# A change to a kernel

A Trainium2 kernel in raw Bass. Each change is traced through the code before it is run; then its result is given, and at the end why.

## The inputs

From the reference program:

~~~python
kernel_name = 'mk_gnn_resnorm_d2_gnn_r32_d7b6f4'
~~~

The reference program's inputs, by name, type and shape:

~~~text
x: float32 [3125, 64]
src: int32 [100000]
dst: int32 [100000]
edge_attr_16: float32 [100000, 16]
L0_gnn_W_att: float32 [64, 16]
L0_gnn_W_i: float32 [64, 64]
L0_gnn_b_i: float32 [64]
L0_gnn_W_j: float32 [64, 64]
L0_gnn_b_j: float32 [64]
L0_gnn_W_v: float32 [64, 64]
L0_gnn_b_v: float32 [64]
L0_gnn_res_dense_W: float32 [3, 64, 64]
L0_gnn_res_dense_b: float32 [3, 64]
L0_gnn_res_res_W: float32 [3, 64, 64]
L0_gnn_res_res_b: float32 [3, 64]
L0_gnn_gate: float32 [64]
L1_gnn_l1_wq: float32 [64, 128]
L1_gnn_l1_bq: float32 [128]
L1_gnn_l1_wk: float32 [64, 128]
L1_gnn_l1_bk: float32 [128]
L1_gnn_l1_wv: float32 [64, 128]
L1_gnn_l1_bv: float32 [128]
L1_gnn_l1_ws: float32 [64, 64]
L1_gnn_l1_bs: float32 [64]
L1_gnn_l2_wq: float32 [64, 128]
L1_gnn_l2_bq: float32 [128]
L1_gnn_l2_wk: float32 [64, 128]
L1_gnn_l2_bk: float32 [128]
L1_gnn_l2_wv: float32 [64, 128]
L1_gnn_l2_bv: float32 [128]
L1_gnn_l2_ws: float32 [64, 64]
L1_gnn_l2_bs: float32 [64]
~~~

## The kernel

This version passes the check below. Parts that the changes do not touch are left out, as marked.

~~~python
from contextlib import ExitStack
import concourse.bass as bass
from concourse import mybir
N = 3125
E = 100000
F = 64
R = 16
P = 125
NT = N // P
G = 8
EP = 128
EJ = -(-E // (EP * 2 * G)) * 2 * G
NG = EJ // G
# ... lines 14 to 17 left out
HALF = (NT + 1) // 2
HC = HALF * P
LC = HC // 5
CH = 7
LOADS = 2 * 7 + 2
BLK = 4
MW = 112
D = BLK * MW
ND = CH * D
# ... lines 27 to 29 left out
SLOTS = 28
# ... lines 31 to 48 left out
assert SLOTS == NT + LEAD and EARLY + 7 == JPP == NT - 4 and NT + JLEAD == EARLY
assert ND >= N and D <= 512 and MW <= P
FILLS = 50
# ... lines 52 to 57 stand in the diff
PIECES = 3
BEHIND = 4
KC = N // 2
KEY0 = KC * (ND + 1)
EARLIER = 2 * ROUND * EP
# ... lines 63 to 65 left out
HEADS = 2
EXP_LN_SET = 6
ATT = CH * NT
def build(nc, x, src, dst, edge_attr, W_att, W_i, b_i, W_j, b_j, W_v, b_v, rd_W, rd_b, rr_W, rr_b, gate,
          wq1, bq1, wk1, bk1, wv1, bv1, ws1, bs1, wq2, bq2, wk2, bk2, wv2, bv2, ws2, bs2, out):
    f32 = mybir.dt.float32
    f16 = mybir.dt.float16
    bf16 = mybir.dt.bfloat16
    i32 = mybir.dt.int32
    ALU = mybir.AluOpType
    ACT = mybir.ActivationFunctionType
    AX = mybir.AxisListType.X
# ... lines 78 to 83 stand in the diff
    with ctx:
        ctx.enter_context(nc.allow_non_contiguous_dma(reason="short bias columns"))
        def sb(name, cols, dt=f32):
            return ctx.enter_context(nc.sbuf_tensor(name, [128, cols], dt))
        sems = {}
        def sem(name):
            if name not in sems:
                sems[name] = ctx.enter_context(nc.semaphore(name))
            return sems[name]
        T = sb("scores", SLOTS * HEADS * D)
        XH = sb("nodes_and_gaps", QN * D + ON * F)
        X1t, Ht = XH[:, 0:QN * D], XH[:, QN * D:QN * D + ON * F]
        SKt = sb("dense_weights", 9 * 128)
        hTt = sb("h_features", ND)
        qTt = sb("q_features", ND)
        kTt = sb("k_features", ND)
        Vt = sb("v_nodes", NT * HEADS * F)
        Rt = sb("running_max", HEADS * D)
        MBt = sb("max_of_targets", HEADS * D)
        CL = sb("counts_and_logs", CBUFS * QN * D)
        WL = sb("layer_weights", 128 + 128 + 128 + 64)
# ... lines 105 to 115 stand in the diff
        X = CL[0:P, 2000:2000 + (NT + 1) * F].rearrange("p (j h f) -> p j h f", h=2, f=F)
        X1 = X1t[0:P, 0:NT * F].rearrange("p (t f) -> p t f", f=F)
        H = Ht[0:P, 0:NT * F].rearrange("p (t f) -> p t f", f=F)
        BD = grid(SKt, 9, 0, 128)
        BDraw = grid(T, 9, 0, 128)
        xT2 = CL[:, 4600:4600 + HC]
        M = kTt[:, 0:HC]
        Z = qTt[:, 0:HC]
        LG = Vt[:, 0:HC]
        XA = hTt[:, 0:HC]
        XJ = T[:, 1200:1200 + HC]
        XJn = grid(T, NT + 1, 3000, F, P)
# ... lines 128 to 132 left out
        def taken(n):
            o = take(n)
            return T[:, o:o + n]
        def taken16(n, dt):
            return taken((n + 1) // 2).bitcast(dt)
        gx = [X1t[:, u * G * F:(u + 1) * G * F] for u in range(2)]
        f8 = [taken(G * R), taken(G * R)]
        fT = taken(EP)
# ... lines 141 to 147 stand in the diff
        WattT = T[0:R, o:o + F]
        iota_i = taken(LOW).bitcast(i32)
        iota_h = taken16(LOW, f16)
        msg, left = (Ht[:, u * G * F:(u + 1) * G * F] for u in range(2))
        pieces = taken16(PIECES * G * F, bf16).rearrange("p (i c) -> p i c", i=PIECES)
        onehot = taken16(G * LOW, bf16).rearrange("p (s c) -> p s c", s=G)
        spread = taken16(G * PIECES * HI * F, bf16).rearrange("p (s i h f) -> p s i h f", s=G, i=PIECES, h=HI)
        src_i = taken(EJ).bitcast(i32)
        dst_o = take(EJ)
        dst_i = T[:, dst_o:dst_o + EJ].bitcast(i32)
        hi_all, lo_all, key_all, trash_all = (taken(EJ) for _ in range(4))
# ... lines 159 to 165 stand in the diff
        def col(n):
            sc[0] += n
            assert sc[0] <= 192
            return small[:, sc[0] - n:sc[0]]
        moved, weight, los, keyc = (col(G) for _ in range(4))
        hi_is = col(HI * G).rearrange("p (k s) -> p k s", k=HI)
        hi_k = col(HI * G).rearrange("p (k s) -> p k s", k=HI)
        dcur = [col(G).bitcast(i32) for _ in range(2)]
        cidx = [col(G).bitcast(i32) for _ in range(2)]
# ... lines 175 to 181 stand in the diff
        RM, MB = (t[0:P, :].rearrange("p (h d) -> p h d", h=HEADS) for t in (Rt, MBt))
        RP = PS[0:P, 6:8, 0:D]
        C5 = [CL[0:P, r * QN * D:(r + 1) * QN * D].rearrange("p (t d) -> p t d", t=QN) for r in range(CBUFS)]
        qT, kT = qTt[:, :], kTt[:, :]
        V = Vt[0:P, :].rearrange("p (t h c) -> p t h c", t=NT, h=HEADS)
# ... lines 187 to 195 left out
        lnsq = grid(T, NT, 10000, F, P)
        osum, ovar = T[0:MW, 9000:9000 + ON], T[0:MW, 9100:9100 + ON]
        osq = grid(T, ON, 10000, F, MW)
# ... lines 199 to 233 left out
        AO, DEN = PS[:, 4, 0:D], PS[:, 5, 0:D]
# ... lines 235 to 243 left out
        def edge_parts(a):
            cut = LONGS * (SHORT + 1)
            return [(slice(0, LONGS), SHORT + 1, a[0:cut]), (slice(LONGS, EP), SHORT, a[cut:E])]
        def load_features(eng, g, u):
            for q, width, rows in edge_parts(edge_attr):
                v = rows.rearrange("(p j) r -> p (j r)", p=q.stop - q.start)
                n = G * R
# ... lines 251 to 256 stand in the diff
            for i, w in enumerate((W_i, W_j, W_v)):
                eng.dma_start(BDraw[q, i, q], w).then_inc(sem("weights_loaded"), 16)
            for i, w in ((3, rd_W), (6, rr_W)):
                eng.dma_start(BDraw[q, i:i + 3, q], w.rearrange("k g f -> g k f")).then_inc(sem("weights_loaded"), 16)
            for i, b in enumerate((b_i, b_j, b_v, gate)):
                eng.dma_start(BC[q, i:i + 1], b.rearrange("(f o) -> f o", o=1)).then_inc(sem("weights_loaded"), 16)
            for i, b in ((4, rd_b), (7, rr_b)):
                eng.dma_start(BC[q, i:i + 3], b.rearrange("k f -> f k")).then_inc(sem("weights_loaded"), 16)
        block = ctx.enter_context(nc.Block())
        @block.sync
        def _(sp):
# ... lines 268 to 273 left out
            for a, dest in ((src, src_i), (dst, dst_i)):
# ... lines 275 to 285 left out
            for l, (wq, bq, wk, bk, wv, bv, ws, bs) in enumerate(layers):
# ... lines 287 to 290 left out
                sp.dma_start(BR[:, 128 * l:128 * l + 128], bv.rearrange("(o f) -> o f", o=1).to_broadcast([128, 128])).then_inc(sem("layer_weights"), 16)
            sp.dma_start(BC[F:128, 16:17], layers[0][7].rearrange("(f o) -> f o", o=1)).then_inc(sem("layer_weights"), 16)
            sp.dma_start(BR[:, 256:320], layers[1][7].rearrange("(o f) -> o f", o=1).to_broadcast([128, F])).then_inc(sem("layer_weights"), 16)
            sp.wait_ge(sem("count_added"), 16 * EJ)
# ... lines 295 to 323 left out
        def _(pool):
            nc.gpsimd.memset(BDraw, 0.0).then_inc(sem("bd_zeroed"), 1)
            nc.gpsimd.iota(src_i[:, SHORT:EJ], pattern=[[0, EJ - SHORT]], base=N, channel_multiplier=0).then_inc(sem("edges_padded"), 1)
            nc.gpsimd.memset(T[:, dst_o + SHORT:dst_o + EJ], 0.0).then_inc(sem("edges_padded"), 1)
            nc.gpsimd.memset(ident[:, :], 0.0).then_inc(sem("ident_zeroed"), 1)
            pool.wait_ge(sem("ident_zeroed"), 1)
            nc.gpsimd.affine_select(out=ident[:, :], in_=ident[:, :], compare_op=ALU.not_equal, fill=1.0, base=0,
                                    pattern=[[-1, 128]], channel_multiplier=1).then_inc(sem("ident_ready"), 1)
            nc.gpsimd.memset(Wblk, 0.0).then_inc(sem("wblk_zeroed"), 1)
            nc.gpsimd.memset(cfill, EMPTY).then_inc(sem("fills_set"), 1)
            nc.gpsimd.iota(iota_i, pattern=[[1, LOW]], base=0, channel_multiplier=0).then_inc(sem("iota_set"), 1)
            nc.gpsimd.memset(low, float(EARLIER)).then_inc(sem("low_set"), 1)
            pool.wait_ge(sem("low_set"), 1)
# ... lines 337 to 342 stand in the diff
                pool.indirect_dma_start(gx[u][:, s * F:(s + 1) * F], None, xj_dram,
                                        bass.IndirectOffsetOnAxis(ap=dcur[u][:, s:s + 1], axis=0)
                                        ).then_inc(sem(f"gathered{u}"), 16)
            def scatter(h, s, index, value):
                if s % ROUND == 0:
                    pool.wait_ge(sem("count_added"), 16 * G * h + 16 * s)
                    settled()
                pool.indirect_dma_start(cnt_dram, bass.IndirectOffsetOnAxis(ap=index[:, s:s + 1], axis=0),
                                        value[:, s:s + 1], None, compute_op=ALU.add
                                        ).then_inc(sem("count_added"), 16)
            def group(g, u, scatters):
# ... lines 354 to 356 left out
                settled()
                for s in range(0, G, ROUND):
                    if scatters:
# ... lines 360 to 366 stand in the diff
            pool.wait_ge(sem("counts_cleared"), 16 * FILLS)
            with pool.Fori(BEHIND // 2, NG // 2) as k:
                for u in range(2):
                    group(2 * k + u, u, True)
            pool.wait_ge(sem("indexed"), 2 * NG)
            for h in range(NG - BEHIND, NG):
                for s in range(G):
                    scatter(h, s, cidx_all[:, h * G:(h + 1) * G], cnt_all[:, h * G:(h + 1) * G])
            def normalize(g):
                pool.wait_ge(sem("sums_out"), 2 * (g + 1))
                pool.wait_ge(sem("sums_inverted"), 2 * (g + 1))
                nc.gpsimd.tensor_tensor(AOn, AOn, DN, ALU.mult).then_inc(sem("normalized"), 1)
            def take_gap(k):
                if k in POOLED:
                    pool.wait_ge(sem("gaps_ready"), POOLED.index(k) + 1)
                    nc.gpsimd.tensor_tensor(C5[k % CBUFS], C5[k % CBUFS], G5[POOLED.index(k) % 2], ALU.subtract).then_inc(sem("gap_taken"), 1)
# ... lines 383 to 385 left out
            for g in range(2 * CH):
                pool.wait_ge(sem("max_spread"), g + 1)
                for i in range(NT):
# ... lines 389 to 395 left out
                    if not by_vector(g, i):
                        t = Ts[:, (g * NT + i) % SLOTS]
                        nc.gpsimd.tensor_tensor(t, t, MB, ALU.subtract).then_inc(sem("shifted"), 1)
# ... lines 399 to 401 left out
                if g == JOIN - 1:
                    normalize(g)
                    for b in range(7):
# ... lines 405 to 407 left out
                        nc.gpsimd.tensor_tensor(v, v, BR[0:P, 128:256].unsqueeze(1).to_broadcast([P, n, 128]), ALU.add).then_inc(sem("v_biased"), 1)
            normalize(LAST)
        @block.scalar
        def _(act):
# ... lines 412 to 432 left out
            nc.scalar.activation(xT2[:, 0:1500].rearrange("p (a b) -> p a b", a=3), pairs[0], ACT.Copy).then_inc(sem("xT_copied"), 1)
            nc.scalar.activation(xT2[:, 1500:HC].rearrange("p (a b) -> p a b", a=1), pairs[1], ACT.Copy).then_inc(sem("xT_copied"), 1)
# ... lines 435 to 438 left out
            nc.scalar.activation(BD[:, 0:8, :].rearrange("p (a b) c -> p a (b c)", a=2), PS[:, 4:6, :], ACT.Copy).then_inc(sem("bd_ready"), 1)
            nc.scalar.activation(BD[:, 8, :], PS[:, 6, 0:128], ACT.Copy).then_inc(sem("bd_ready"), 1)
            act.wait_ge(sem("watt_in_psum"), 1)
            nc.scalar.activation(WattT, PS[0:R, 7, 0:F], ACT.Copy).then_inc(sem("wattT_copied"), 1)
# ... lines 443 to 445 left out
            for h in range(2):
                nc.scalar.activation(XJn[:, HALF * h:HALF * h + 12, :].rearrange("p (a b) f -> p a b f", a=3),
                                     PS[0:P, 0:3, :].rearrange("p a (b h f) -> p a b h f", h=2, f=F)[:, :, :, h, :],
# ... lines 449 to 454 stand in the diff
            act.wait_ge(sem("wattT_copied"), 1)
            for j in range(G):
# ... lines 457 to 462 stand in the diff
                nc.scalar.activation(fT, PS[:, 7, 0:EP], ACT.Copy).then_inc(sem("fT_copied"), 1)
            def edge_group(g, last):
                act.wait_ge(sem("messages"), g + 1)
                nc.scalar.activation(pieces[:, 0, :], msg, ACT.Copy).then_inc(sem("piece1"), 1)
                act.wait_ge(sem("left1"), g + 1)
# ... lines 468 to 484 stand in the diff
                for a in range(5):
                    n = 5 * k + a
# ... lines 487 to 497 left out
            for h in range(2):
                nc.scalar.activation(H[:, HALF * h:HALF * h + 12, :].rearrange("p (a b) f -> p a b f", a=3),
                                     PS[0:P, 0:3, :].rearrange("p a (b h f) -> p a b h f", h=2, f=F)[:, :, :, h, :],
                                     ACT.Copy).then_inc(sem("y_nodes"), 1)
            nc.scalar.activation(H[:, 12, :], PS[0:P, 3, 0:F], ACT.Copy).then_inc(sem("y_nodes"), 1)
# ... lines 503 to 528 left out
            def copy_v(b):
                n = min(4, NT - 4 * b)
                act.wait_ge(sem("v_in_psum"), 7 + b + 1)
                nc.scalar.activation(V[:, 4 * b:4 * b + n].rearrange("p t h c -> p t (h c)"),
                                     PS[0:P, 4 + b % 2, 0:n * 128].rearrange("p (t c) -> p t c", t=n), ACT.Copy).then_inc(sem("v_copied"), 1)
            def spread(g):
# ... lines 535 to 560 left out
            for g in range(2 * CH + 1):
# ... lines 562 to 595 left out
                if g <= LAST:
                    spread(g)
# ... lines 598 to 604 left out
        def _(dve):
            ssp_n, lin_n = [0], [0]
            def ssp(z, dest):
                ssp_n[0] += 1
                dve.wait_ge(sem("ssp_ln"), ssp_n[0])
                nc.vector.scalar_tensor_tensor(dest, z, 0.0, LG, ALU.max, ALU.add).then_inc(sem("ssp_done"), 1)
            chain = [0]
            def link(ins):
                chain[0] += 1
                ins.then_inc(sem("vector_chain"), 1)
                dve.wait_ge(sem("vector_chain"), chain[0])
            nc.vector.memset(BC[:, 17:18], GAP_BIAS).then_inc(sem("sum_bias_set"), 1)
# ... lines 617 to 625 stand in the diff
            link(nc.vector.tensor_copy(trash, trash_i))
            dve.wait_ge(sem("iota_set"), 1)
            nc.vector.tensor_copy(iota_h, iota_i).then_inc(sem("iota_ready"), 1)
            dve.wait_ge(sem("low_ready"), 1)
# ... lines 630 to 637 stand in the diff
                nc.vector.scalar_tensor_tensor(key_all, srcf_all, float(ND), dstf_all, ALU.mult, ALU.add).then_inc(sem("vector_chain"), 1)
                chain[0] += 1
                link(nc.vector.tensor_scalar(hi_all, srcf_all, float(LO), None, ALU.is_ge))
# ... lines 641 to 650 stand in the diff
                if not first:
                    dve.wait_ge(sem("count_added"), 16 * G * (h - 1))
# ... lines 653 to 707 stand in the diff
            prepare_edges()
            for u in range(2):
# ... lines 710 to 726 stand in the diff
                for u in range(2):
                    edge_group(2 * k + u, u, k, counts=False)
            for u in range(2):
                edge_group(NG - 2 + u, u, NG // 2 - 1, last=True, end=u == 1)
            dve.wait_ge(sem("tile_summed"), G * NG)
            nc.vector.memset(AGG[:, HALF - 1, 1, :], 0.0).then_inc(sem("pad_zeroed"), 1)
            copies = 0
            for b in range(HI):
                for h in range(2):
                    his = [k for k in range(HI) if (HI * k + b >= HALF) == h]
                    j = HI * his[0] + b - HALF * h
                    nc.vector.tensor_copy(AGG[:, j:j + HI * (len(his) - 1) + 1:HI, h, :], sums[b][:, his[0]:his[-1] + 1, :]
# ... lines 739 to 744 left out
            nc.vector.tensor_tensor(M[:, 0:1500].rearrange("p (a b) -> p a b", a=3), M[:, 0:1500].rearrange("p (a b) -> p a b", a=3),
                                    pairs[0], ALU.add).then_inc(sem("m_part"), 1)
            nc.vector.tensor_tensor(M[:, 1500:HC], M[:, 1500:HC], PS[:, 3, 0:P], ALU.add).then_inc(sem("m_part"), 1)
            dve.wait_ge(sem("m_part"), 2)
            dve.sem_inc(sem("m_updated"), 1)
            for k in range(3):
# ... lines 751 to 754 left out
                for a in range(5):
                    dve.wait_ge(sem("block_ln"), 5 * k + a + 1)
                    nc.vector.scalar_tensor_tensor(cols(XA, a), cols(Z, a), 0.0, cols(LG, a), ALU.max, ALU.add).then_inc(sem("block_ssp"), 1)
# ... lines 758 to 761 left out
            for a in range(5):
                dve.wait_ge(sem("block_ln"), 15 + a + 1)
                nc.vector.scalar_tensor_tensor(cols(XA, a), cols(M, a), 0.0, cols(LG, a), ALU.max, ALU.add).then_inc(sem("block_ssp"), 1)
# ... lines 765 to 895 left out
        def _(pe):
            lin_n = [0]
            def lin(w, v):
                pe.wait_ge(sem("lin_used"), lin_n[0])
                lin_n[0] += 1
                for a in range(5):
                    ins = nc.tensor.matmul(PS[:, a, 0:LC], BD[:, w, :], v[:, a * LC:(a + 1) * LC], start=True, stop=True)
                ins.then_inc(sem("lin_done"), 1)
            pe.wait_ge(sem("ident_ready"), 1)
            pe.wait_ge(sem("x_loaded"), 64)
            pe.wait_ge(sem("pad_zeroed"), 1)
            def to_features(a, name):
                for j in range(HALF):
                    ins = nc.tensor.transpose(block_at[j], a[:, j, :, :].rearrange("p h f -> p (h f)"), ident[0:P, 0:P])
                ins.then_inc(sem(name), 1)
            def to_nodes(a, name):
                for j in range(HALF):
                    ins = nc.tensor.transpose(node_at[j], a[:, j * P:(j + 1) * P], ident[:, :])
                ins.then_inc(sem(name), 1)
            to_features(X, "x_blocks")
            pe.wait_ge(sem("weights_loaded"), 16 * 22)
            for i in range(9):
                ins = nc.tensor.transpose(PS[:, 4 + i // 4, (i % 4) * 128:(i % 4 + 1) * 128], BDraw[:, i, :], ident[:, :])
            ins.then_inc(sem("bd_in_psum"), 1)
            pe.wait_ge(sem("watt_loaded"), 16)
            nc.tensor.transpose(PS[0:R, 7, 0:F], Watt, ident[0:F, 0:F]).then_inc(sem("watt_in_psum"), 1)
            pe.wait_ge(sem("bd_ready"), 2)
            pe.wait_ge(sem("ssp_done"), 1)
            lin(1, XA)
            pe.wait_ge(sem("ssp_done"), 2)
# ... lines 926 to 942 stand in the diff
                nc.tensor.transpose(PS[:, 7, 0:EP], f8[u], ident[:, :]).then_inc(sem("fT_in_psum"), 1)
            def filters(g):
# ... lines 945 to 950 stand in the diff
                for b in range(HI):
                    for i in range(PIECES):
                        ins = nc.tensor.matmul(PS[:, b, 0:HI * F], onehot[:, s, b * P:b * P + 128], spread[:, s, i].rearrange("p h f -> p (h f)"),
                                               start=first and s == 0 and i == 0, stop=False, skip_group_check=True)
                ins.then_inc(sem("tile_summed"), 1)
            def edge_group(g, u, k, first, last):
                for s in range(G):
# ... lines 958 to 974 stand in the diff
                for u in range(2):
                    edge_group(2 * k + u, u, k, False, False)
            for u in range(2):
                edge_group(NG - 2 + u, u, NG // 2 - 1, False, u == 1)
# ... lines 979 to 996 left out
            for b in range(7):
                n = min(4, NT - 4 * b)
                for t in range(n):
                    ins = nc.tensor.transpose(PS[0:F, b, t * P:(t + 1) * P], X1[:, 4 * b + t, :], ident[0:P, 0:P])
                ins.then_inc(sem("h_block"), 1)
# ... lines 1002 to 1008 left out
            for b in range(7):
                if b >= 2:
                    pe.wait_ge(sem("v_copied"), b - 1)
                for t in range(4 * b, min(4 * b + 4, NT)):
                    ins = nc.tensor.matmul(PS[0:P, 6 + b % 2, t % 4 * 128:(t % 4 + 1) * 128], h_(0, t * P, P), wv_(0), start=True, stop=True)
                ins.then_inc(sem("v_in_psum"), 1)
# ... lines 1015 to 1022 left out
            def next_v(b):
                if b >= 2:
                    pe.wait_ge(sem("v_copied"), 7 + b - 1)
                for t in range(4 * b, min(4 * b + 4, NT)):
                    to = PS[0:P, 4 + b % 2, t % 4 * 128:(t % 4 + 1) * 128]
                    ins = nc.tensor.matmul(to, h_(1, t * P, P), wv_(1), start=True, stop=True)
                ins.then_inc(sem("v_in_psum"), 1)
            def scores(g, i):
# ... lines 1031 to 1037 left out
                for h in range(HEADS):
                    q = slice(F * h, F * h + F)
                    ins = nc.tensor.matmul(score_slot[slot_of(g, i)][:, h, :], kT[q, i * P:(i + 1) * P], qT[q, c * D:(c + 1) * D], start=True, stop=True)
                ins.then_inc(sem("scores_in_psum"), 1)
            def move_max(g):
                pe.wait_ge(sem("max_run"), (g + 1) * (NT - 1))
                for q in range(BLK * HEADS):
                    ins = nc.tensor.transpose(PS[0:MW, 6 + q // BLK, q % BLK * P:(q % BLK + 1) * P], Rt[0:P, q * MW:(q + 1) * MW], ident[0:P, 0:P])
                ins.then_inc(sem("max_moved"), 1)
            def spread_max(g):
                pe.wait_ge(sem("max_ready"), g + 1)
                for q in range(BLK * HEADS):
                    ins = nc.tensor.matmul(PS[0:P, 6 + q // BLK, q % BLK * MW:(q % BLK + 1) * MW], mrow[:, q:q + 1].to_broadcast([MW, P]),
                                           ident[0:MW, 0:MW], start=True, stop=True)
                ins.then_inc(sem("max_in_psum"), 1)
            def weighted(g, i):
# ... lines 1054 to 1064 left out
                for e in range(i - i % 2, i + 1):
                    for h in range(HEADS):
                        q = 2 * (e % 2) + h
                        ins = nc.tensor.matmul(DEN[32 * q:32 * q + 32, :], ones, Ts[:, (n - i + e) % SLOTS, h, :],
# ... lines 1069 to 1073 left out
            def project(g):
# ... lines 1075 to 1081 left out
                for q in range(BLK):
                    to, a = PS[0:MW, part_bank, q * F:(q + 1) * F], c * D + q * MW
                    nc.tensor.matmul(to, AOn[:, q * MW:(q + 1) * MW], halves, start=True, stop=False)
                    ins = nc.tensor.matmul(to, hTt[:, a:a + MW], skip_and_ws, start=False, stop=True)
# ... lines 1086 to 1175 left out
~~~

## The check

Each version is built for the chip and then run in the instruction-level simulator with its race detector on. The run must end, and the outputs must be finite and agree with the reference within bounds. A version can fail by a data race, a semaphore race, a deadlock, NaN or inf, wrong values, a read of memory that it has not written, or a refusal by the build. The simulator fills memory that was never written with NaN and refuses most reads of bytes that still belong to an earlier tile.

## Change 1, to the kernel above

~~~diff
--- before.py
+++ after.py
@@ -52,6 +52,9 @@
 EARLY_FILLS = 8
 ROUND = 4
 FILL = -(-(N * ND + ROUND * EP) // (128 * FILLS))
+FETCHED = (G - 1,)
+NF = len(FETCHED)
+KB = 112
 HI = 5
 LO = N // HI
 LOW = LO + 7
@@ -78,6 +81,8 @@
     layers = [(wq1, bq1, wk1, bk1, wv1, bv1, ws1, bs1), (wq2, bq2, wk2, bk2, wv2, bv2, ws2, bs2)]
     xj_dram = nc.dram_tensor("xj_rows", [N, F], f32, kind="Internal").ap()
     cnt_dram = nc.dram_tensor("edge_counts", [128 * FILLS * FILL, 1], f32, kind="Internal").ap()
+    key_dram = nc.dram_tensor("tile_keys", [EJ, EP], f32, kind="Internal").ap()
+    target_dram = nc.dram_tensor("fetch_targets", [NG, NF * 5 * EP], f16, kind="Internal").ap()
     cnt_fills = cnt_dram.rearrange("(p a b) o -> p a (b o)", p=128, a=FILLS)
     cnt_rows = cnt_dram[0:N * ND, :].rearrange("(t p d) o -> p t (d o)", p=P, t=NT)
     ctx = ExitStack()
@@ -105,11 +110,8 @@
         BR = sb("bias_rows", 2 * 128 + 64)
         BC = sb("bias_columns", 19)
         ident = sb("identity", 128)
-        identh = sb("identity16", 128, f16)
         small = sb("small", 224)
         halfc = sb("half_column", 1)
-        kh = sb("keys16", 2 * G, f16)
-        identk = sb("identity_scaled16", 128, f16)
         PS = ctx.enter_context(nc.psum_tensor("PS", [128, 8, 512], f32))
         def grid(t, a, off=0, b=None, parts=128):
             return t[0:parts, off:off + a * b].rearrange("p (a b) -> p a b", b=b)
@@ -141,7 +143,15 @@
         Wblk = taken(G * F)
         low = hTt[:, HC:HC + (2 * ROUND - 1) * EP]
         lowh = taken16((2 * ROUND - 1) * EP, bf16)
-        ranked = taken16(G * ROUND * EP, bf16).rearrange("p (s c) -> p s c", s=G)
+        ranked = taken16(2 * ROUND * EP, bf16).rearrange("p (s c) -> p s c", s=2)
+        target_oh = taken16(NF * 5 * EP, bf16).rearrange("p (c e) -> p c e", c=NF * 5)[0:P]
+        target_rows = [t[0:P, 0:NF * 5 * EP // 2].bitcast(f16) for t in (Rt, MBt)]
+        target_cut = taken16(NF * 5 * EP, f16).rearrange("p (c e) -> p c e", c=NF * 5)[0:NG]
+        target_hi = Vt[:, HC:HC + NF * NG]
+        target_lo = Vt[:, HC + NF * NG:HC + 2 * NF * NG]
+        hi_matches = Vt[:, HC + 2 * NF * NG:HC + (2 + HI) * NF * NG]
+        key_rows = [taken(G * EP) for _ in range(2)]
+        key_turned = grid(Rt, EJ // KB, 0, EP, KB)
         o = take(R)
         Watt = T[0:F, o:o + R]
         o = take(F)
@@ -159,7 +169,6 @@
         at[0] = max(at[0], 11600)
         cnt_all = taken(EJ)
         cidx_all = taken(EJ).bitcast(i32)
-        srch_all, dsth_all = taken16(EJ, f16), taken16(EJ, f16)
         assert at[0] <= SLOTS * HEADS * D, at[0]
         srcf_all, dstf_all = cnt_all, trash_all
         sc = [0]
@@ -175,7 +184,17 @@
         cnt = [col(G) for _ in range(2)]
         trash_i = col(ROUND).bitcast(i32)
         trash = col(ROUND)
-        srch, dsth = kh[:, 0:G], kh[:, G:2 * G]
+        hi_now = col(NF * HI)
+        lane_i = col(1).bitcast(i32)
+        lane = col(1)
+        rest = XJ[0:P, 0:NT * F].rearrange("p (h c f) -> p c h f", h=HI, c=5)
+        rows_f32 = XJn[:, 0:NT, :].rearrange("p (h c) f -> p c h f", c=5)
+        third = PIECES * HI * F // 2
+        table = [t[0:P, HC + third * j:HC + third * j + third].bitcast(bf16).rearrange("p (i h f) -> p i h f", i=PIECES, h=HI)
+                 for t, n in ((qTt, 3), (kTt, 2)) for j in range(n)]
+        rows_out = [PS[:, 5, 0:HI * F], PS[:, 7, EP:EP + HI * F]][0:NF]
+        keys_at = [PS[0:KB, 5 + j // 4, (j % 4) * EP:(j % 4 + 1) * EP] for j in range(EJ // KB)]
+        targets_at = [PS[0:NG, 7, (f + 1) * EP:(f + 2) * EP] for f in range(NF)]
         sums = [PS[0:P, b, 0:HI * F].rearrange("p (h f) -> p h f", h=HI) for b in range(HI)]
         AGG = X
         Ts = T[0:P, :].rearrange("p (s h d) -> p s h d", s=SLOTS, h=HEADS)
@@ -251,6 +270,13 @@
                 if isinstance(g, int) and g == TAILG:
                     n = (width - g * G) * R
                 eng.dma_start(f8[u][q, 0:n], v[:, bass.ds(g * (G * R), n)]).then_inc(sem(f"f_loaded{u}"), 16)
+        def load_keys(eng, g, u):
+            eng.dma_start(key_rows[u].rearrange("p (o c) -> p o c", o=1),
+                          key_dram.rearrange("(g s) e -> g (s e)", s=G)[bass.ds(g, 1), :].unsqueeze(0).to_broadcast([EP, 1, G * EP])
+                          ).then_inc(sem(f"keys_loaded{u}"), 16)
+        def load_targets(eng, g, u):
+            eng.dma_start(target_rows[u].rearrange("p (o c) -> p o c", o=1),
+                          target_dram[bass.ds(g, 1), :].unsqueeze(0).to_broadcast([P, 1, NF * 5 * EP])).then_inc(sem(f"targets_loaded{u}"), 16)
         def load_weights(eng, h):
             eng.wait_ge(sem("bd_zeroed"), 1)
             q = slice(64 * h, 64 * h + 64)
@@ -337,6 +363,7 @@
             nc.gpsimd.affine_select(out=low, in_=low, compare_op=ALU.is_gt, fill=1.0, base=(ROUND - 1) * EP,
                                     pattern=[[-1, (2 * ROUND - 1) * EP]], channel_multiplier=1).then_inc(sem("low_ready"), 1)
             nc.gpsimd.iota(trash_i, pattern=[[EP, ROUND]], base=N * ND, channel_multiplier=1).then_inc(sem("trash_iota"), 1)
+            nc.gpsimd.iota(lane_i, pattern=[[0, 1]], base=0, channel_multiplier=1).then_inc(sem("lanes_set"), 1)
             def settled():
                 pool.sem_inc(sem("pool_waited"), 1)
             def gather(g, u, s):
@@ -360,7 +387,8 @@
                         for e in range(ROUND):
                             scatter(g - BEHIND, s + e, cidx[u], cnt[u])
                     for e in range(ROUND):
-                        gather(g, u, s + e)
+                        if s + e not in FETCHED:
+                            gather(g, u, s + e)
             pool.wait_ge(sem("xj_stored"), 32)
             for g in range(BEHIND):
                 group(g, g % 2, False)
@@ -449,6 +477,8 @@
                                      ACT.Copy).then_inc(sem("xj_part"), 1)
                 nc.scalar.activation(XJn[:, HALF * h + 12, :], PS[0:P, 3, F * h:F * h + F], ACT.Copy).then_inc(sem("xj_part"), 1)
             act.wait_ge(sem("xj_part"), 4)
+            for c in range(5):
+                nc.scalar.activation(table[c][:, 0], rows_f32[:, c], ACT.Copy).then_inc(sem("table_first"), 1)
             for q in (slice(0, SPLIT), slice(SPLIT, P)):
                 act.dma_start(xj_dram.rearrange("(t p) f -> p t f", p=P)[q], XJn[q, 0:NT, :]).then_inc(sem("xj_stored"), 16)
             act.wait_ge(sem("wblk_zeroed"), 1)
@@ -457,6 +487,16 @@
                 act.dma_start(Wblk[R * j:R * j + R, F * j:F * j + F], WattT).then_inc(sem("wblk_ready"), 16)
             lin_bias(0)
             ssp(Z)
+            act.wait_ge(sem("keys_turned"), 1)
+            nc.scalar.activation(key_turned[:, 0:4], PS[0:KB, 5, :].rearrange("p (j e) -> p j e", j=4), ACT.Copy).then_inc(sem("keys_out"), 1)
+            nc.scalar.activation(key_turned[:, 4:7], PS[0:KB, 6, 0:3 * EP].rearrange("p (j e) -> p j e", j=3), ACT.Copy).then_inc(sem("keys_out"), 1)
+            act.wait_ge(sem("keys_out"), 2)
+            act.dma_start(key_dram.rearrange("(j p) e -> p j e", p=KB), key_turned).then_inc(sem("rows_stored"), 16)
+            act.wait_ge(sem("targets_cut"), 5 * NF)
+            act.dma_start(target_dram.rearrange("g (c e) -> g c e", e=EP), target_cut).then_inc(sem("rows_stored"), 16)
+            act.wait_ge(sem("table_rest"), 5)
+            for c in range(5):
+                nc.scalar.activation(table[c][:, 1], rest[:, c], ACT.Copy).then_inc(sem("table_second"), 1)
             def copy_fT(g):
                 act.wait_ge(sem("fT_in_psum"), g + 1)
                 act.wait_ge(sem("g_in_psum"), g)
@@ -468,17 +508,30 @@
                 nc.scalar.activation(pieces[:, 1, :], left, ACT.Copy).then_inc(sem("piece2"), 1)
                 if not last:
                     copy_fT(g + 1)
+            def load_edges(g, u):
+                act.wait_ge(sem("matched"), G * (g - 1))
+                load_keys(act, g, u)
+                act.wait_ge(sem("target_matched"), NF * (g - 1))
+                load_targets(act, g, u)
+            act.wait_ge(sem("rows_stored"), 32)
+            for u in range(2):
+                load_keys(act, u, u)
+                load_targets(act, u, u)
             copy_fT(0)
             load_features(act, 2, 0)
             for u in range(2):
                 edge_group(u, False)
+                load_edges(u + 2, u)
                 load_features(act, u + 3, 1 - u)
             with act.Fori(1, NG // 2 - 2) as k:
                 for u in range(2):
                     edge_group(2 * k + u, False)
+                    load_edges(2 * k + u + 2, u)
                     load_features(act, 2 * k + u + 3, 1 - u)
             for u in range(4):
                 edge_group(NG - 4 + u, u == 3)
+                if u < 2:
+                    load_edges(NG - 2 + u, u)
                 if u == 0:
                     load_features(act, NG - 1, 1)
             for k in range(4):
@@ -617,9 +670,6 @@
             nc.vector.memset(BC[:, 18:19], 0.5e-16).then_inc(sem("sum_bias_set"), 1)
             nc.vector.memset(halfc[:, :], 0.5).then_inc(sem("half_set"), 1)
             nc.vector.memset(X[:, HALF - 1, 1, :], 0.0).then_inc(sem("pad_zeroed"), 1)
-            dve.wait_ge(sem("ident_ready"), 1)
-            nc.vector.tensor_copy(identh[:, :], ident[:, :]).then_inc(sem("ident16_ready"), 1)
-            nc.vector.tensor_scalar(identk[:, :], ident[:, :], float(ND), None, ALU.mult).then_inc(sem("ident16_ready"), 1)
             for k in range(HI):
                 nc.vector.memset(hi_k[:, k, :], float(k)).then_inc(sem("hi_numbers"), 1)
             dve.wait_ge(sem("trash_iota"), 1)
@@ -630,8 +680,6 @@
             nc.vector.tensor_copy(lowh, low).then_inc(sem("low16_ready"), 1)
             def prepare_edges():
                 dve.wait_ge(sem("edges_loaded"), 64)
-                nc.vector.tensor_scalar(srch_all, src_i, float(-KC), None, ALU.add).then_inc(sem("edges_ready"), 1)
-                nc.vector.tensor_scalar(dsth_all, dst_i, float(-KC), None, ALU.add).then_inc(sem("edges_ready"), 1)
                 nc.vector.tensor_copy(dstf_all, dst_i).then_inc(sem("vector_chain"), 1)
                 chain[0] += 1
                 link(nc.vector.tensor_copy(srcf_all, src_i))
@@ -641,10 +689,19 @@
                 for k in range(2, HI + 1):
                     link(nc.vector.scalar_tensor_tensor(hi_all, srcf_all, float(k * LO), hi_all, ALU.is_ge, ALU.add))
                 nc.vector.scalar_tensor_tensor(lo_all, hi_all, float(-LO), srcf_all, ALU.mult, ALU.add).then_inc(sem("edges_ready"), 1)
+                for f, b in enumerate(FETCHED):
+                    targets = dstf_all[:, b:EJ:G]
+                    his, los = target_hi[:, f * NG:(f + 1) * NG], target_lo[:, f * NG:(f + 1) * NG]
+                    link(nc.vector.tensor_scalar(his, targets, float(LO), None, ALU.is_ge))
+                    for k in range(2, HI + 1):
+                        link(nc.vector.scalar_tensor_tensor(his, targets, float(k * LO), his, ALU.is_ge, ALU.add))
+                    nc.vector.scalar_tensor_tensor(los, his, float(-LO), targets, ALU.mult, ALU.add).then_inc(sem("targets_split"), 1)
+                    for k in range(HI):
+                        link(nc.vector.tensor_scalar(hi_matches[:, f * HI + k:NG * NF * HI:NF * HI], his, float(k), None, ALU.is_equal))
                 for e in range(ROUND):
                     link(nc.vector.tensor_scalar(trash_all[:, e:EJ:ROUND], key_all[:, e:EJ:ROUND], -1.0, trash[:, e:e + 1], ALU.mult, ALU.add))
                 nc.vector.tensor_scalar(key_all, key_all, float(-KEY0), None, ALU.add).then_inc(sem("edges_ready"), 1)
-                dve.wait_ge(sem("edges_ready"), 4)
+                dve.wait_ge(sem("edges_ready"), 2)
             def stage_targets(g, u):
                 nc.vector.tensor_copy(dcur[u], dst_i[:, bass.ds(g * G, G)]).then_inc(sem("targets_staged"), 1)
             def stage_counts(h, u, first):
@@ -653,55 +710,87 @@
                 nc.vector.tensor_copy(cidx[u], cidx_all[:, bass.ds(h * G, G)]).then_inc(sem("counts_staged"), 1)
                 nc.vector.tensor_copy(cnt[u], cnt_all[:, bass.ds(h * G, G)]).then_inc(sem("counts_staged"), 1)
             def stage_keys(g):
-                dve.wait_ge(sem("keys_in_psum"), 2 * g)
-                nc.vector.tensor_copy(srch, srch_all[:, bass.ds(g * G, G)]).then_inc(sem("keys_staged"), 1)
-                nc.vector.tensor_copy(dsth, dsth_all[:, bass.ds(g * G, G)]).then_inc(sem("keys_staged"), 1)
                 nc.vector.tensor_copy(keyc, key_all[:, bass.ds(g * G, G)]).then_inc(sem("key_columns"), 1)
-            def dedupe(g):
+            def match(g, s, u):
+                r, e = s // ROUND, s % ROUND
+                if not isinstance(g, int) or G * g + s > 1:
+                    dve.wait_ge(sem("matched"), G * g + s - 1)
+                nc.vector.scalar_tensor_tensor(ranked[:, s % 2, :], key_rows[u][:, r * ROUND * EP:(r + 1) * ROUND * EP], keyc[:, s:s + 1],
+                                               lowh[:, EP * (ROUND - 1 - e):EP * (2 * ROUND - 1 - e)], ALU.is_equal, ALU.mult,
+                                               accum_out=weight[:, s:s + 1]).then_inc(sem("matched"), 1)
+            def await_keys(g, u, k):
+                dve.wait_ge(sem("key_columns"), g + 1)
+                dve.wait_ge(sem(f"keys_loaded{u}"), 16 * (k + 1))
+            def index_counts(g):
                 sl = bass.ds(g * G, G)
-                dve.wait_ge(sem("key_columns"), g + 1)
-                for s in range(G):
-                    e = s % ROUND
-                    if e == 0:
-                        dve.wait_ge(sem("keys_in_psum"), 2 * g + s // ROUND + 1)
-                    nc.vector.scalar_tensor_tensor(ranked[:, s, :], PS[:, 5, 0:ROUND * EP], keyc[:, s:s + 1],
-                                                   lowh[:, EP * (ROUND - 1 - e):EP * (2 * ROUND - 1 - e)], ALU.is_equal, ALU.mult,
-                                                   accum_out=weight[:, s:s + 1]).then_inc(sem("matched"), 1)
                 dve.wait_ge(sem("matched"), G * (g + 1))
                 nc.vector.tensor_copy(cnt_all[:, sl], weight).then_inc(sem("indexed"), 1)
                 nc.vector.scalar_tensor_tensor(moved, weight, float(EARLIER), trash_all[:, sl], ALU.is_ge, ALU.mult).then_inc(sem("moved"), 1)
                 dve.wait_ge(sem("moved"), g + 1)
                 nc.vector.scalar_tensor_tensor(cidx_all[:, sl], key_all[:, sl], float(KEY0), moved, ALU.add, ALU.add).then_inc(sem("indexed"), 1)
+            def match_target(g, f, u, k):
+                dve.wait_ge(sem(f"targets_loaded{u}"), 16 * (k + 1))
+                dve.wait_ge(sem("rows_in_psum"), NF * g)
+                nc.vector.tensor_scalar(target_oh[:, 5 * f:5 * f + 5, :].rearrange("p c e -> p (c e)"),
+                                        target_rows[u][:, f * 5 * EP:(f + 1) * 5 * EP], lane[0:P], None, ALU.is_equal
+                                        ).then_inc(sem("target_matched"), 1)
+            def take_rows(g, u):
+                nc.vector.tensor_copy(hi_now, hi_matches[:, bass.ds(g * (NF * HI), NF * HI)]).then_inc(sem("hi_staged"), 1)
+                dve.wait_ge(sem("hi_staged"), g + 1)
+                for k in range(HI):
+                    for f, b in enumerate(FETCHED):
+                        to = gx[u][:, b * F:(b + 1) * F]
+                        part = rows_out[f][:, k * F:(k + 1) * F]
+                        his = hi_now[:, f * HI + k:f * HI + k + 1]
+                        if k == 0:
+                            dve.wait_ge(sem("rows_in_psum"), NF * g + f + 1)
+                            nc.vector.tensor_scalar(to, part, his, None, ALU.mult).then_inc(sem("rows_taken"), 1)
+                        else:
+                            dve.wait_ge(sem("rows_taken"), NF * HI * g + NF * (k - 1) + f + 1)
+                            nc.vector.scalar_tensor_tensor(to, part, his, to, ALU.mult, ALU.add).then_inc(sem("rows_taken"), 1)
             def match_low(g, s, first):
                 if not first:
                     dve.wait_ge(sem("tile_summed"), G * (g - 1) + s + 1)
                 nc.vector.tensor_scalar(onehot[:, s, :], iota_h, los[:, s:s + 1], None, ALU.is_equal).then_inc(sem("low_matched"), 1)
-            def compute(g, u, k, first, counts, last):
+            def compute(g, u, k, first, counts, last, end):
                 sl = bass.ds(g * G, G)
                 nc.vector.tensor_copy(los, lo_all[:, sl]).then_inc(sem("rows_staged"), 1)
                 nc.vector.tensor_tensor(hi_is, hi_all[:, sl].unsqueeze(1).to_broadcast([EP, HI, G]), hi_k, ALU.is_equal
                                         ).then_inc(sem("rows_staged"), 1)
-                dve.wait_ge(sem(f"gathered{u}"), 16 * G * (k + 1))
+                take_rows(g, u)
+                dve.wait_ge(sem(f"gathered{u}"), 16 * (G - NF) * (k + 1))
+                dve.wait_ge(sem("rows_taken"), NF * HI * (g + 1))
                 dve.wait_ge(sem("g_in_psum"), g + 1)
                 nc.vector.tensor_tensor(msg, gx[u], PS[:, 6, :], ALU.mult).then_inc(sem("messages"), 1)
                 if not last:
                     stage_targets(g + 2, u)
                 dve.wait_ge(sem("rows_staged"), 2 * g + 2)
-                for s in range(4):
+                for s in range(2):
                     match_low(g, s, first)
                 dve.wait_ge(sem("messages"), g + 1)
                 dve.wait_ge(sem("piece1"), g + 1)
                 nc.vector.tensor_tensor(left, msg, pieces[:, 0, :], ALU.subtract).then_inc(sem("left1"), 1)
-                for s in range(4, G):
+                for s in range(2, 4):
                     match_low(g, s, first)
                 dve.wait_ge(sem("left1"), g + 1)
                 dve.wait_ge(sem("piece2"), g + 1)
                 nc.vector.tensor_tensor(pieces[:, 2, :], left, pieces[:, 1, :], ALU.subtract).then_inc(sem("piece3"), 1)
                 dve.wait_ge(sem("piece3"), g + 1)
                 for s in range(G):
-                    for k in range(HI):
-                        nc.vector.tensor_scalar(spread[:, s, :, k, :], pieces[:, :, s * F:(s + 1) * F], hi_is[:, k, s:s + 1], None, ALU.mult
+                    if s >= 4:
+                        match_low(g, s, first)
+                    for h in range(HI):
+                        nc.vector.tensor_scalar(spread[:, s, :, h, :], pieces[:, :, s * F:(s + 1) * F], hi_is[:, h, s:s + 1], None, ALU.mult
                                                 ).then_inc(sem("tile_spread"), 1)
+                    if end:
+                        continue
+                    if s == 0:
+                        await_keys(g + 1, 1 - u, k + u)
+                    match(g + 1, s, 1 - u)
+                    if s in range(1, 1 + NF):
+                        match_target(g + 1, s - 1, 1 - u, k + u)
+                if not end:
+                    index_counts(g + 1)
                 if counts is not None:
                     stage_counts(g + 2 - BEHIND, u, counts)
             ssp(xT2, XA)
@@ -710,17 +799,33 @@
                 stage_targets(u, u)
             stage_keys(0)
             ssp(Z, XJ)
+            dve.wait_ge(sem("lanes_set"), 1)
+            nc.vector.tensor_copy(lane, lane_i).then_inc(sem("lanes_ready"), 1)
+            dve.wait_ge(sem("targets_turned"), 1)
+            for f in range(NF):
+                for c in range(5):
+                    nc.vector.tensor_scalar(target_cut[:, 5 * f + c, :], targets_at[f], float(-P * c), None, ALU.add).then_inc(sem("targets_cut"), 1)
+            dve.wait_ge(sem("table_first"), 5)
+            for c in range(5):
+                nc.vector.tensor_tensor(rest[:, c], rows_f32[:, c], table[c][:, 0], ALU.subtract).then_inc(sem("table_rest"), 1)
             ssp(Z, M)
+            dve.wait_ge(sem("table_second"), 5)
+            for c in range(5):
+                nc.vector.tensor_tensor(table[c][:, 2], rest[:, c], table[c][:, 1], ALU.subtract).then_inc(sem("table_third"), 1)
             dve.wait_ge(sem("low16_ready"), 1)
             dve.wait_ge(sem("iota_ready"), 1)
             dve.wait_ge(sem("hi_numbers"), HI)
-            dedupe(0)
+            dve.wait_ge(sem("lanes_ready"), 1)
+            await_keys(0, 0, 0)
+            for s in range(G):
+                match(0, s, 0)
+            index_counts(0)
+            for f in range(NF):
+                match_target(0, f, 0, 0)
             def edge_group(g, u, k, first=False, counts=None, last=False, end=False):
                 if not end:
                     stage_keys(g + 1)
-                compute(g, u, k, first, counts, last)
-                if not end:
-                    dedupe(g + 1)
+                compute(g, u, k, first, counts, last, end)
             for g in range(BEHIND):
                 edge_group(g, g % 2, g // 2, g == 0, None if g < BEHIND - 2 else g == BEHIND - 2)
             with dve.Fori(BEHIND // 2, NG // 2 - 1) as k:
@@ -926,17 +1031,18 @@
             to_nodes(XJ, "xj_in_psum")
             pe.wait_ge(sem("xj_part"), 4)
             lin(0, XA)
+            pe.wait_ge(sem("wattT_copied"), 1)
+            pe.wait_ge(sem("targets_split"), NF)
+            for f in range(NF):
+                ins = nc.tensor.transpose(targets_at[f], target_lo[:, f * NG:(f + 1) * NG], ident[:, :])
+            ins.then_inc(sem("targets_turned"), 1)
+            pe.wait_ge(sem("edges_ready"), 2)
+            for j in range(EJ // KB):
+                ins = nc.tensor.transpose(keys_at[j], key_all[:, j * KB:(j + 1) * KB], ident[:, :])
+            ins.then_inc(sem("keys_turned"), 1)
             pe.wait_ge(sem("lin_used"), 2)
-            pe.wait_ge(sem("ident16_ready"), 2)
-            pe.wait_ge(sem("wattT_copied"), 1)
-            def match_keys(g, b):
-                pe.wait_ge(sem("keys_staged"), 2 * g + 2)
-                pe.wait_ge(sem("matched"), G * g + 4 * b)
-                for s in range(4 * b, 4 * b + 4):
-                    o = (s - 4 * b) * EP
-                    nc.tensor.matmul(PS[:, 5, o:o + EP], srch[:, s:s + 1].to_broadcast([EP, EP]), identk[:, :], start=True, stop=False)
-                    ins = nc.tensor.matmul(PS[:, 5, o:o + EP], dsth[:, s:s + 1].to_broadcast([EP, EP]), identh[:, :], start=False, stop=True)
-                ins.then_inc(sem("keys_in_psum"), 1)
+            pe.wait_ge(sem("targets_cut"), 5 * NF)
+            pe.wait_ge(sem("keys_out"), 2)
             def turn_features(g, u, k):
                 pe.wait_ge(sem(f"f_loaded{u}"), 32 * (k + 1))
                 pe.wait_ge(sem("fT_copied"), g)
@@ -945,6 +1051,14 @@
                 pe.wait_ge(sem("fT_copied"), g + 1)
                 pe.wait_ge(sem("messages"), g)
                 nc.tensor.matmul(PS[:, 6, :], fT, Wblk, start=True, stop=True).then_inc(sem("g_in_psum"), 1)
+            def fetch_rows(g, f):
+                pe.wait_ge(sem("target_matched"), NF * g + f + 1)
+                pe.wait_ge(sem("rows_taken"), NF * HI * g)
+                for c in range(5):
+                    for i in range(PIECES):
+                        ins = nc.tensor.matmul(rows_out[f], target_oh[:, 5 * f + c, :], table[c][:, i].rearrange("p h f -> p (h f)"),
+                                               start=c == 0 and i == 0, stop=c == 4 and i == PIECES - 1)
+                ins.then_inc(sem("rows_in_psum"), 1)
             def sum_tile(g, s, first):
                 pe.wait_ge(sem("low_matched"), G * g + s + 1)
                 pe.wait_ge(sem("tile_spread"), HI * (G * g + s + 1))
@@ -958,17 +1072,18 @@
                     sum_tile(g, s, first)
                     if last:
                         continue
-                    if s == 2:
-                        match_keys(g + 1, 0)
+                    if s == 0:
                         turn_features(g + 1, 1 - u, k + u)
-                    if s == 5:
-                        match_keys(g + 1, 1)
+                    if s == 3:
                         filters(g + 1)
-            match_keys(0, 0)
+                    if s in range(4, 4 + NF):
+                        fetch_rows(g + 1, s - 4)
             turn_features(0, 0, 0)
-            match_keys(0, 1)
             pe.wait_ge(sem("wblk_ready"), 16 * G)
             filters(0)
+            pe.wait_ge(sem("table_third"), 5)
+            for f in range(NF):
+                fetch_rows(0, f)
             for u in range(2):
                 edge_group(u, u, 0, u == 0, False)
             with pe.Fori(1, NG // 2 - 1) as k:
~~~

### Trace

1. Hunks in order.
 - Constants: `FETCHED=(7,)`, `NF=1`, `KB=112`.
 - DRAM: `key_dram` [784,128] f32, `target_dram` [98,640] f16.
 - SBUF: drops `identh`, `identk`, `kh`, `srch_all`, `dsth_all`; `ranked` shrinks to two slots; adds `target_oh`, `target_cut`, `key_rows`, `rest`, `table`, `hi_now`, `lane`, and views of `Rt`, `MBt`, `Vt`.
 - PSUM: `keys_at` banks 5 and 6, `targets_at` bank 7, `rows_out` bank 5.
 - Pool: lane iota, seven gathers per group.
 - ACT: table pieces, key and target stores, `load_edges`.
 - DVE: target split, matching against `key_rows`, `take_rows`, reordered `compute`.
 - PE: transposes, `fetch_rows`; `match_keys` goes.

2. Numbers. EJ = 49*16 = 784, NG = 98, EJ/KB = 7. `key_turned` takes 7*128 = 896 columns, exactly `HEADS*D` = 2*448. `third` = 480; HC = 1625; qTt reaches 1625+1440 = 3065, below ND = 3136. Vt reaches 1625+7*98 = 2311, below 3200. `small` totals 32+80+16+16+16+8+5+2 = 175, under the assert of 192.

3. T space. Growth is 1152 columns before `cnt_all`, and 784 vanish after it. The visible takes come to about 18980 columns of 25088, so even a start above `XJn` (4664) leaves room. The body of `take` is left out.

4. Does the row fetch pick the right node? A node is 625*hi + lo, with lo = 125*c + lane, so t = 5*hi + c. `rows_f32` splits t as `(h c)`, and `rest` splits likewise. `target_cut` holds lo-125c, from -500 to 624, all exact in f16. For one c the value equals a lane 0..124, giving one 1 per target. The matmul has K=125, M=128, N=320 and both operands bf16; `hi_matches` then selects h. The three bf16 pieces are residuals, as in `pieces`. Pads target node 0, which is harmless to the addressing.

5. Strided columns: `dstf_all[:, 7:784:8]` gives 98. `hi_matches[:, k:490:5]` gives 98, and group g reads 5g..5g+4. These match.

6. `dstf_all` is `trash_all`. Is it destroyed before the split reads it? The split loop stands above the loop writing `trash_all`, on the same queue; VectorE is strict FIFO, and five linked waits stand between the `los` read and that overwrite. `los` reads `his` only after `link`. PE reads `target_lo` after `targets_split` 1, and `key_all` after `edges_ready` 2, the second being the final `-KEY0` pass. The count dropped from 4 to 2 because two incrementing instructions were removed.

7. PSUM setup. Bank 7 held WattT until `wattT_copied`, which PE awaits before `targets_at`. Banks 5 and 6 held BD, and `bd_ready` 2 was awaited earlier. `lin` uses banks 0-4 only. Before `turn_features(0)`, PE waits `targets_cut` 5, `keys_out` 2 and `lin_used` 2. So no bank is rewritten while ACT or DVE reads it, which the Trainium skill calls an error for any two engines sharing a bank and quadrant.

8. Startup circle? DVE waits `targets_turned`; PE reaches it after `xj_part` 4 and `lin(0, XA)`, neither of which needs DVE's later code. ACT runs `lin_bias(0)` and `ssp(Z)` before `keys_turned`. It then waits `targets_cut` and `table_rest`, both issued before DVE's `ssp(Z, M)`, whose log ACT has already produced. DVE waits `table_second`, which ACT makes before `rows_stored`. The order is acyclic.

9. `rest` overwrites XJ. PE's transposes of XJ precede `xj_part`, which precedes `table_first` 5, which DVE awaits. The later `rest` read by DVE is covered by `table_second`, which followed `table_rest`.

10. Key path. `key_turned` row p, slot j goes to DRAM row j*112+p, and the row view `(g s) e` restores tiles 8g..8g+7. Both stores share `rows_stored`, but ACT waits for the full 32; the Trainium skill warns only about partial counts with shared semaphores. The target load into Rt comes after 32, so `key_turned` has been read by then.

11. Loads by hand. Groups 0 and 1 are loaded up front; group 0 then loads 2 into buffer 0 after `matched` >= 8, which is group 0's matches. A middle trip k=20, u=1 (group 41) loads 43 after `matched` >= 336, groups 0..41. The loop ends at k=46, loading 95; the tail loads 96 and 97. DVE waits `16*(k+u+1)` for group g+1: group 1 gives 16 on buffer 1, group 2 gives 32 on buffer 0. Only one load per semaphore is ever in flight.

12. `ranked` has two slots: `match` s=2 of group 0 waits `matched` 1, the first slot's writer; group 1 s=0 waits 7. The `weight` columns are read after all eight. `keyc` is restaged after `index_counts` waited for the matches.

13. `fetch_rows(g+1)` waits `target_matched` g+2 and `rows_taken` 5(g+1). DVE makes the latter at the start of group g and the former after spread 1. DVE needs only older `tile_summed` values, so PE at s=4 cannot block it. `take_rows` waits `rows_in_psum` g+1, and each accumulation waits 5g+k. At group 97, `end` skips matching while PE's `last` skips fetching; both agree.

14. Moving `match_low` for s>=4 into the spread loop: does it weaken the guard on `spread[:, s]`? `match_low(g, s)` awaits `tile_summed` 8(g-1)+s+1 just before that s is spread; s<4 were awaited earlier. The guard is exact.

15. Gathers: `if s + e not in FETCHED` leaves 7, and DVE waits `16 * (G - NF) * (k + 1)`, i.e. 112 then 224. Lines 354 to 356 of the pool are left out. Column 7 of `gx[u]` is written only by DVE, after its own wait on `messages` for the earlier `msg` read.

16. Filters: turning at s=0 and filtering at s=3 still leave ACT's `copy_fT(g+1)` reachable, since it needs only `piece2` and `g_in_psum` g+1. Banks 5, 6 and 7 start their own groups, so the open sums in banks 0-4 keep their bits.

17. Legality: f16 input with f32 pointer scalars, one PSUM input per DVE instruction, f32 transposes. Nothing is refused on the printed lines.

18. Weighing: no fault found. The riskiest access is bank 5, shared by the key transposes and then by rows refetched each group; `keys_out` 2 and `rows_taken` 5g close it. What remains is hidden `take` placement and semaphore totals. A pass is the forecast.

Verdict before the run: it passes the check (chance of passing: 77 in 100).

### Result

The version passed the check. It also gave the right result on a Trainium2 chip.

## Why change 1 passed

A near version failed with a data race:

~~~text
RaceCondition: Single-core race (core 0)
WRITE(scores) without proper synchronization with prior op WRITE(scores) which is DVE instruction #60, but this WRITE is only synchronized with DVE instructions through #53.
[cut]
~~~

From that version to this one:

~~~diff
--- before.py
+++ after.py
@@ -714,4 +714,6 @@
             def match(g, s, u):
                 r, e = s // ROUND, s % ROUND
+                if not isinstance(g, int) or G * g + s > 1:
+                    dve.wait_ge(sem("matched"), G * g + s - 1)
                 nc.vector.scalar_tensor_tensor(ranked[:, s % 2, :], key_rows[u][:, r * ROUND * EP:(r + 1) * ROUND * EP], keyc[:, s:s + 1],
                                                lowh[:, EP * (ROUND - 1 - e):EP * (2 * ROUND - 1 - e)], ALU.is_equal, ALU.mult,
~~~

The easiest place to break is `ranked`, cut from `G` slots to two. `match` writes `ranked[:, s % 2, :]`, so match n = G*g+s overwrites the slot that match n-2 wrote, on the same engine.

`dve.wait_ge(sem("matched"), G * g + s - 1)` keeps it ordered: a count of n-1 means that matches 0 to n-2 have finished. Group 0, s=2 waits for 1; group 1, s=0 waits for 7. Only matches 0 and 1 skip the wait, and each opens a fresh slot. Inside the loop `g` is symbolic, so the wait is always there.

The near version lacks exactly those two lines. Its message names WRITE(scores) against WRITE(scores) on DVE #60, synchronized only through #53. `ranked` lies in `scores`, so the pair is likely two matches two apart; the message does not name the slot. The deciding rule comes from that message: queue order alone did not order two DVE writes to the same bytes.

In the earlier kernel each of the eight tiles had its own slot, and `dedupe` waited for `matched` at `G * (g + 1)` before the next group reused them. No printed line reads `ranked`; only `accum_out` is used. What the near version does on a chip is not run.

The trace in hindsight. The forecast was right. Step 12 decided it: it recounts two slots, 1 for group 0 s=2 and 7 for group 1 s=0, and both agree with the code. Step 18 nevertheless ranked bank 5 as the riskiest access, while the near run broke on `ranked`.

Step 16 is false where it says `copy_fT(g+1)` "needs only `piece2` and `g_in_psum` g+1": its printed waits are `fT_in_psum` g+2 and `g_in_psum` g+1. PE supplies the former through `turn_features(g + 1, ...)` at s=0, so its conclusion stands.

The space sum in step 3 rests on the unseen `take`, and step 8 on unseen semaphore totals. The pass settles both for the build and the simulator, and the chip run gave the right result.

To carry over. When a scratch buffer gets fewer slots than the writes that rotate through it, check that each write waits for completion of the previous write to the same slot, even on one VectorE queue and even if nothing reads the scratch.
